# A change to a kernel

A Trainium2 kernel in raw Bass. Each change is traced through the code before it is run; then its result is given, and at the end why.

## The reference

~~~python
import numpy as np
import jax
import jax.numpy as jnp
def _softmax(x, axis=-1):
    return jax.nn.softmax(x, axis=axis)
def _gelu(x):
    return jax.nn.gelu(x, approximate=True)
def _silu(x):
    return jax.nn.silu(x)
def _sigmoid(x):
    return jax.nn.sigmoid(x)
def _layernorm(x, axis=-1, eps=1e-05):
    m = jnp.mean(x, axis=axis, keepdims=True)
    v = jnp.var(x, axis=axis, keepdims=True)
    return (x - m) / jnp.sqrt(v + eps)
def _scatter_add(tgt, idx, src, axis=0):
    return tgt.at[idx].add(src)
def _segment_sum(src, seg, n):
    return jax.ops.segment_sum(src, seg, n)
kernel_name = 'mk_gnn_resnorm_d2_gnn_r8_27842c'
def setup_inputs(seed: int=0):
    np.random.seed(seed)
    _w = jnp.asarray
    def _rec_inputs():
        import jax
        import jax.numpy as jnp
        _gk = jax.random.key(seed)
        x = -0.0001006 + 1 * jax.random.normal(jax.random.fold_in(_gk, 1), (12500, 96), jnp.float32)
        src = jax.random.randint(jax.random.fold_in(_gk, 2), (200000,), 0, 12500, jnp.int32)
        dst = jax.random.randint(jax.random.fold_in(_gk, 3), (200000,), 0, 12500, jnp.int32)
        _o = jnp.argsort(dst, stable=True)
        src = src[_o]
        dst = dst[_o]
        edge_attr_17 = jax.random.uniform(jax.random.fold_in(_gk, 12), (200000, 17), jnp.float32, 0.0, 1)
        return (x, src, dst, edge_attr_17)
    x, src, dst, edge_attr_17 = _rec_inputs()
    def _L0_gnn_setup():
        import jax, jax.numpy as jnp
        import numpy as np
        N = 6250
        E = 100000
        D = 96
        ED = 17
        key = jax.random.key(seed)
        ks = jax.random.split(key, 12)
        x = jax.random.normal(ks[0], (N, D), dtype=jnp.float32)
        edge_index = jax.random.randint(ks[1], (2, E), 0, N, dtype=jnp.int64)
        edge_attr = jax.random.uniform(ks[2], (E, ED), dtype=jnp.float32)
        s = 1.0 / np.sqrt(ED)
        W1 = jax.random.uniform(ks[3], (D, ED), jnp.float32, -s, s)
        b1 = jax.random.uniform(ks[4], (D,), jnp.float32, -s, s)
        s = 1.0 / np.sqrt(D)
        W2 = jax.random.uniform(ks[5], (D, D), jnp.float32, -s, s)
        b2 = jax.random.uniform(ks[6], (D,), jnp.float32, -s, s)
        Ws = jax.random.uniform(ks[7], (D, D), jnp.float32, -s, s)
        bs = jax.random.uniform(ks[8], (D,), jnp.float32, -s, s)
        Wn = jax.random.uniform(ks[9], (D, D), jnp.float32, -s, s)
        bn = jax.random.uniform(ks[10], (D,), jnp.float32, -s, s)
        return {'x': x, 'edge_index': edge_index, 'edge_attr': edge_attr, 'W1': W1, 'b1': b1, 'W2': W2, 'b2': b2, 'Ws': Ws, 'bs': bs, 'Wn': Wn, 'bn': bn}
    _L0_gnn_all = _L0_gnn_setup()
    _L0_gnn_in = {k: v for k, v in _L0_gnn_all.items() if k in ('W1', 'b1', 'W2', 'b2', 'Ws', 'bs', 'Wn', 'bn')}
    del _L0_gnn_all
    def _L1_gnn_setup():
        import jax, jax.numpy as jnp
        import numpy as np
        N_NODES = 6250
        N_EDGES = 100000
        D_IN = 96
        D_HID = 96
        D_OUT = 96
        EPS = 1e-12
        def _sage_pool_layer(x, src, dst, Wp, bp, Ws, Wn, b, n_nodes):
            m = jax.nn.relu(x @ Wp + bp)
            msgs = m[src]
            agg = jax.ops.segment_max(msgs, dst, num_segments=n_nodes)
            agg = jnp.where(jnp.isfinite(agg), agg, 0.0)
            return x @ Ws + agg @ Wn + b
        def _l2norm(h):
            n = jnp.linalg.norm(h, axis=1, keepdims=True)
            return h / jnp.maximum(n, EPS)
        key = jax.random.key(seed)
        ks = jax.random.split(key, 16)
        x = jax.random.normal(ks[0], (N_NODES, D_IN), dtype=jnp.float32)
        src = jax.random.randint(ks[1], (N_EDGES,), 0, N_NODES)
        dst = jax.random.randint(ks[2], (N_EDGES,), 0, N_NODES)
        s = 1.0 / np.sqrt(D_IN)
        return {'x': x, 'src': src, 'dst': dst, 'Wp1': jax.random.normal(ks[3], (D_IN, D_IN), dtype=jnp.float32) * s, 'bp1': jnp.zeros((D_IN,), jnp.float32), 'Ws1': jax.random.normal(ks[4], (D_IN, D_HID), dtype=jnp.float32) * s, 'Wn1': jax.random.normal(ks[5], (D_IN, D_HID), dtype=jnp.float32) * s, 'b1': jnp.zeros((D_HID,), jnp.float32), 'Wp2': jax.random.normal(ks[6], (D_HID, D_HID), dtype=jnp.float32) * s, 'bp2': jnp.zeros((D_HID,), jnp.float32), 'Ws2': jax.random.normal(ks[7], (D_HID, D_OUT), dtype=jnp.float32) * s, 'Wn2': jax.random.normal(ks[8], (D_HID, D_OUT), dtype=jnp.float32) * s, 'b2': jnp.zeros((D_OUT,), jnp.float32)}
    _L1_gnn_all = _L1_gnn_setup()
    _L1_gnn_in = {k: v for k, v in _L1_gnn_all.items() if k in ('Wp1', 'bp1', 'Ws1', 'Wn1', 'b1', 'Wp2', 'bp2', 'Ws2', 'Wn2', 'b2')}
    del _L1_gnn_all
    return {'x': x, 'src': src, 'dst': dst, 'edge_attr_17': edge_attr_17, 'L0_gnn_W1': _L0_gnn_in['W1'], 'L0_gnn_b1': _L0_gnn_in['b1'], 'L0_gnn_W2': _L0_gnn_in['W2'], 'L0_gnn_b2': _L0_gnn_in['b2'], 'L0_gnn_Ws': _L0_gnn_in['Ws'], 'L0_gnn_bs': _L0_gnn_in['bs'], 'L0_gnn_Wn': _L0_gnn_in['Wn'], 'L0_gnn_bn': _L0_gnn_in['bn'], 'L1_gnn_Wp1': _L1_gnn_in['Wp1'], 'L1_gnn_bp1': _L1_gnn_in['bp1'], 'L1_gnn_Ws1': _L1_gnn_in['Ws1'], 'L1_gnn_Wn1': _L1_gnn_in['Wn1'], 'L1_gnn_b1': _L1_gnn_in['b1'], 'L1_gnn_Wp2': _L1_gnn_in['Wp2'], 'L1_gnn_bp2': _L1_gnn_in['bp2'], 'L1_gnn_Ws2': _L1_gnn_in['Ws2'], 'L1_gnn_Wn2': _L1_gnn_in['Wn2'], 'L1_gnn_b2': _L1_gnn_in['b2']}
def reference(x, src, dst, edge_attr_17, L0_gnn_W1, L0_gnn_b1, L0_gnn_W2, L0_gnn_b2, L0_gnn_Ws, L0_gnn_bs, L0_gnn_Wn, L0_gnn_bn, L1_gnn_Wp1, L1_gnn_bp1, L1_gnn_Ws1, L1_gnn_Wn1, L1_gnn_b1, L1_gnn_Wp2, L1_gnn_bp2, L1_gnn_Ws2, L1_gnn_Wn2, L1_gnn_b2):
    import jax
    import jax.numpy as jnp
    def _L0_gnn_ref(x, edge_index, edge_attr, W1, b1, W2, b2, Ws, bs, Wn, bn):
        import jax, jax.numpy as jnp
        import numpy as np
        N = 6250
        E = 100000
        D = 96
        ED = 17
        src, dst = (edge_index[0], edge_index[1])
        h = jax.nn.relu(edge_attr @ W1.T + b1)
        w = h @ W2.T + b2
        msg = w * x[src]
        agg = jax.ops.segment_sum(msg, dst, num_segments=x.shape[0])
        return jax.nn.relu(x @ Ws.T + bs + agg @ Wn.T + bn)
    def _L1_gnn_ref(x, src, dst, Wp1, bp1, Ws1, Wn1, b1, Wp2, bp2, Ws2, Wn2, b2):
        import jax, jax.numpy as jnp
        import numpy as np
        N_NODES = 6250
        N_EDGES = 100000
        D_IN = 96
        D_HID = 96
        D_OUT = 96
        EPS = 1e-12
        def _sage_pool_layer(x, src, dst, Wp, bp, Ws, Wn, b, n_nodes):
            m = jax.nn.relu(x @ Wp + bp)
            msgs = m[src]
            agg = jax.ops.segment_max(msgs, dst, num_segments=n_nodes)
            agg = jnp.where(jnp.isfinite(agg), agg, 0.0)
            return x @ Ws + agg @ Wn + b
        def _l2norm(h):
            n = jnp.linalg.norm(h, axis=1, keepdims=True)
            return h / jnp.maximum(n, EPS)
        n = x.shape[0]
        h = _sage_pool_layer(x, src, dst, Wp1, bp1, Ws1, Wn1, b1, n)
        h = jax.nn.relu(h)
        h = _l2norm(h)
        h = _sage_pool_layer(h, src, dst, Wp2, bp2, Ws2, Wn2, b2, n)
        h = _l2norm(h)
        return h
    edge_index = jnp.stack([src, dst])
    x = _layernorm(x + _L0_gnn_ref(x, edge_index, edge_attr_17, L0_gnn_W1, L0_gnn_b1, L0_gnn_W2, L0_gnn_b2, L0_gnn_Ws, L0_gnn_bs, L0_gnn_Wn, L0_gnn_bn), axis=-1)
    x = _layernorm(x + _L1_gnn_ref(x, src, dst, L1_gnn_Wp1, L1_gnn_bp1, L1_gnn_Ws1, L1_gnn_Wn1, L1_gnn_b1, L1_gnn_Wp2, L1_gnn_bp2, L1_gnn_Ws2, L1_gnn_Wn2, L1_gnn_b2), axis=-1)
    return x
_drawn_inputs = setup_inputs
def setup_inputs(seed=0):
    import zlib
    import numpy as np
    out = dict(_drawn_inputs(seed))
    spreads = {'L1_gnn_bp1': (0.0, 0.1),
     'L1_gnn_b1': (0.0, 0.1),
     'L1_gnn_bp2': (0.0, 0.1),
     'L1_gnn_b2': (0.0, 0.1)}
    factors = {}
    for name, (base, spread) in spreads.items():
        noise = np.random.default_rng([zlib.crc32(name.encode()), seed]).standard_normal(out[name].shape)
        drawn = base * np.exp(spread * noise) if base else spread * noise
        out[name] = jnp.asarray(drawn.astype(out[name].dtype))
    for name, factor in factors.items():
        out[name] = (out[name] * factor).astype(out[name].dtype)
    return out
~~~

## The kernel

This version passes the check below. Parts that the changes do not touch are left out, as marked.

~~~python
from contextlib import ExitStack
import numpy as np
import concourse.bass as bass
from concourse import mybir
ALU = mybir.AluOpType
ACT = mybir.ActivationFunctionType
AX = mybir.AxisListType
F32 = mybir.dt.float32
BF16 = mybir.dt.bfloat16
# ... lines 10 to 29 stand in the diff
assert CS * TURNS >= NBLK
# ... lines 31 to 36 stand in the diff
            return ctx.enter_context(nc.sbuf_tensor(name, shape, dt))
        def sem(name):
            return ctx.enter_context(nc.semaphore(name))
# ... lines 40 to 46 stand in the diff
                    for i in range(3)]
        x1_tab = nc.dram_tensor("x1_tab", (P, NBLK * D), F32).ap()
        src_idx = sb("src_idx", [P, 2, G], I32)
        ring = sb("ring", [P, 2, G, D])
        run = sb("run", [P, 2, G, D])
        dst_i = sb("dst_i", [P, T], I32)
        dst_hi_i = sb("dst_hi_i", [P, T], I32)
        dst_lo_i = sb("dst_lo_i", [P, T], I32)
        dst_hi = sb("dst_hi", [P, T], BF16)
        dst_lo = sb("dst_lo", [P, T], BF16)
        keep = sb("keep", [P, T])
        keep_b = sb("keep_b", [P, 2, G])
        zeros_w = sb("zeros_w", [P, P], BF16)
        iota_i = sb("iota_i", [P, P], I32)
        iota = sb("iota", [P, P], BF16)
        hot_hi = sb("hot_hi", [P, G, NBLK], BF16)
        hot_lo = sb("hot_lo", [P, G, P], BF16)
# ... lines 64 to 68 left out
        ident = sb("ident", [P, P])
# ... lines 70 to 91 left out
        end_idx = sb("end_idx", [P, NBLK + 2 * C], I32)
        end_slot = sb("end_slot", [P, 2, C], I32)
        agg = sb("agg", [P, 2, C, D])
        aggT = sb("aggT", [D, 2, C * P])
        self_in = sb("self_in", [P, 2, C, D])
        res_in = sb("res_in", [P, 2, C, D])
        t1 = sb("t1", [P, C, D])
        t2 = sb("t2", [P, C, D])
        sq = sb("sq", [P, C, D])
        stat = sb("stat", [P, 3, C])
        bn = sb("bn", [P, C, 6])
        mean_var = sb("mean_var", [P, C, 2])
        scratch = sb("scratch", [P, 2])
        node_new = sb("node_new", [P, 2, C, D])
        nodeT = sb("nodeT", [D1, 2, C * P])
        xT_sb = sb("xT_sb", [D + 2, CS * P])
        pre_sb = sb("pre_sb", [P, CS, D])
        m_sb = sb("m_sb", [P, 2, C, D])
# ... lines 110 to 113 left out
        eps_col = sb("eps_col", [P, 1])
        zero_col = sb("zero_col", [P, 1])
        zrow = sb("zrow", [1, D])
        ps = [ctx.enter_context(nc.psum_tensor(f"ps{i}", [P, 512], F32)) for i in range(8)]
        ps_h, ps_w, ps_hist, ps_pre = ps[0:2], ps[2:4], ps[4], ps[6]
        ps_t, ps_o, ps_ms = ps[0:2], ps[2:4], ps[4:8]
# ... lines 120 to 123 left out
        gathered = [[sem2(f"gathered{ph}_{s}_") for s in range(2)] for ph in range(3)]
# ... lines 125 to 127 left out
        h_ready, h_copied, w_ready, msg_done = sem("h_ready"), sem("h_copied"), sem("w_ready"), sem("msg_done")
        hot_ready, hist_added = sem("hot_ready"), sem("hist_added")
        consts_made, prep = sem("consts_made"), sem("prep")
        keep_copied = sem("keep_copied")
        ends_ready, rows_ready = sem("ends_ready"), sem("rows_ready")
        tables_ready = sem("tables_ready")
        last_T, carried, carry_ready, carry_back = sem("last_T"), sem("carried"), sem("carry_ready"), sem("carry_back")
        head_got, head_ready, head_put = sem("head_got"), sem("head_ready"), sem("head_put")
        hist_copied, hist_summed, end_step, end_ready = sem("hist_copied"), sem("hist_summed"), sem("end_step"), sem("end_ready")
        agg_gathered = sem2("agg_gathered")
        aggT_ready, aggT_copied = sem("aggT_ready"), sem("aggT_copied")
        o_ready, o_used = sem("o_ready"), sem("o_used")
        node_step, node_ready = sem("node_step"), sem("node_ready")
        var_in, std_ready = sem("var_in"), sem("std_ready")
        nodeT_ready, nodeT_copied = sem("nodeT_ready"), sem("nodeT_copied")
        ms_ready, m_copied, self_copied = sem("ms_ready"), sem("m_copied"), sem("self_copied")
        node_in, m_stored, self_stored, new_stored = sem2("node_in"), sem2("m_stored"), sem2("self_stored"), sem2("new_stored")
# ... lines 145 to 157 stand in the diff
        def _(sp):
            sp.sem_inc(step_done, 2 * G + 1)
            sp.sem_inc(h_copied, 2)
            sp.sem_inc(w_ready, 2)
            sp.sem_inc(msg_done, 2)
# ... lines 163 to 165 left out
            sp.sem_inc(nodeT_copied, 2)
            sp.sem_inc(aggT_copied, 2)
# ... lines 168 to 170 left out
            for s in range(2):
                for h in range(2):
                    sp.sem_inc(run_stored[s][h], 16)
                sp.sem_inc(m_stored[s], 16)
                sp.sem_inc(self_stored[s], 16)
                sp.sem_inc(new_stored[s], 16)
            for s in range(2):
                sp.dma_start(src_idx[:, s, :], src[:, s * G:(s + 1) * G]).then_inc(idx_loaded[s], 16)
# ... lines 179 to 181 left out
            for to, of in weights:
                sp.dma_start(to, of).then_inc(weights_loaded, 16)
            for s in range(2):
                sp.dma_start(ea_sb[:, s, :], ea[:, s, :]).then_inc(ea_loaded[s], 16)
            sp.dma_start(xT_sb[0:D, :], xT[:, 0:CS * P]).then_inc(xT_loaded, 16)
# ... lines 187 to 233 stand in the diff
                for s in range(2):
                    if ph:
                        sp.wait_ge(self_stored[s], half * ph + 16)
                    if ph == 2:
# ... lines 238 to 244 stand in the diff
        def _(pool):
            pool.memset(ones[:, :], 1.0).then_inc(prep, 1)
            pool.iota(iota_i[:, :], [[1, P]], base=0, channel_multiplier=0)
            pool.iota(head_base_i[:, :], [[1, 1]], base=-1, channel_multiplier=T)
            pool.wait_ge(prep, 1)
            pool.affine_select(out=ident[:, :], in_=ones[:, :], compare_op=ALU.is_equal, fill=0.0, base=0,
# ... lines 251 to 253 left out
            for ph in range(3):
                table = x_rows if ph == 0 else m_tab[ph - 1]
                if ph:
                    for s in range(2):
                        pool.wait_ge(m_stored[s], 16 * (NC // 2) * ph + 16)
                def gather(i, s, b):
# ... lines 260 to 270 stand in the diff
                pool.wait_ge(tables_ready, 1)
                pool.wait_ge(zero_stored, 16)
                pool.indirect_dma_start(head_rows[:, :], None, states,
                                        bass.IndirectOffsetOnAxis(head_idx[:, 0:1], 0)).then_inc(head_got, 16)
                pool.wait_ge(head_ready, ph + 1)
                pool.indirect_dma_start(states, bass.IndirectOffsetOnAxis(head_idx[:, 0:1], 0),
# ... lines 277 to 290 stand in the diff
            pe.wait_ge(tables_ready, 2)
            pe.wait_ge(consts_made, 1)
            pe.wait_ge(ends_ready, 1)
            for n in range(2):
                mm = nc.tensor.matmul(ps_ms[1][0:D, n * P:(n + 1) * P], ends_b[:, n, :], ident[:, :], start=True, stop=True)
            mm.then_inc(rows_ready, 1)
            def hidden(i, s, b, g):
                bank = (s * NG + g) % 2
                pe.wait_ge(h_copied, b * NG + (g + 1))
                nc.tensor.matmul(ps_h[bank][0:D, :], w1z_sb[:, g, :], ea_sb[:, s, :], start=True, stop=True
                                 ).then_inc(h_ready, 1)
            def weight(i, s, b, g):
                bank = (s * NG + g) % 2
                pe.wait_ge(h_copied, b * NG + (g + 3))
                pe.wait_ge(msg_done, b * NG + (g + 1))
                for q in range(GQ):
                    mm = nc.tensor.matmul(ps_w[bank][:, q * D:(q + 1) * D], hT[:, bank, q * P:(q + 1) * P],
                                          w2a_sb[:, :], start=True, stop=True)
# ... lines 309 to 321 stand in the diff
                if s == 0:
                    pe.wait_ge(xT_loaded, i * 16 + 16)
                    pe.wait_ge(pre_copied, i + 1)
                    for c in range(CS):
                        mm = nc.tensor.matmul(ps_pre[:, c * D:(c + 1) * D], xT_sb[:, c * P:(c + 1) * P], wsa_sb[:, :],
# ... lines 327 to 392 stand in the diff
                    nc.scalar.activation(hT[0:D, bank, :], ps_h[bank][0:D, :], ACT.Relu, bias=b1_sb[:, 0:1]
                                         ).then_inc(h_copied, 1)
                if s == 0:
# ... lines 396 to 452 stand in the diff
            def chain(ins):
# ... lines 454 to 457 left out
            chain(v.memset(run[:, 1, G - 1, :], 0.0))
            v.memset(zrow[:, :], 0.0).then_inc(zero_ready, 1)
            v.memset(zeros_w[:, :], 0.0)
            v.memset(eps_col[:, :], LN_EPS)
# ... lines 462 to 475 left out
            v.tensor_scalar(ends_b[:, 1, :], ones[:, 0:D], ends_f[:, 1:2], None, ALU.mult).then_inc(ends_ready, 1)
# ... lines 477 to 482 left out
            v.tensor_copy(iota[:, :], iota_i[:, :])
            chain(v.tensor_scalar(same_first[:, :], dst_i[:, :], ends_f[:, 0:1], None, ALU.is_equal))
            chain(v.tensor_reduce(head_n[:, :], same_first[:, :], AX.X, ALU.add))
            v.tensor_tensor(head_idx[:, :], head_n[:, :], head_base[:, :], ALU.add)
            dve.wait_ge(rows_ready, 1)
            chain(v.tensor_copy(last_row[:, :], ps_ms[1][0:D, P:2 * P]))
            v.tensor_tensor(cont_row[:, 1:P], ps_ms[1][0:D, 1:P], last_row[:, 0:P - 1], ALU.is_equal)
            chain(v.tensor_tensor(whole_row[:, :], ps_ms[1][0:D, 0:P], last_row[:, :], ALU.is_equal))
            chain(v.tensor_tensor(pass_row[:, :], whole_row[:, :], cont_row[:, :], ALU.mult))
# ... lines 492 to 523 stand in the diff
                dve.wait_ge(last_T, ph + 1)
                v.tensor_tensor_scan(carry[:, 1:P + 1], pass_row[:, :], ps_t[0][0:D, 0:P], 0.0, ALU.mult, merge
                                     ).then_inc(carried, 1)
                dve.wait_ge(carried, ph + 1)
                v.tensor_tensor(carry_in[:, :], cont_row[:, :], carry[:, 0:P], ALU.mult).then_inc(carry_ready, 1)
                if ph == 0:
                    dve.wait_ge(hist_summed, 1)
                    chain(v.tensor_tensor_scan(nodes_cum[:, :], ones[:, 0:NBLK], ps_ms[1][:, P:P + NBLK], 0.0, ALU.mult, ALU.add))
                    chain(v.tensor_tensor(end_a[:, :], nodes_cum[:, :], ps_ms[1][:, P:P + NBLK], ALU.subtract))
# ... lines 533 to 535 left out
                    chain(v.tensor_tensor(end_b[:, :], end_a[:, :], some[:, :], ALU.mult))
                    chain(v.tensor_scalar(end_idx[:, 0:NBLK], end_b[:, :], float(ZROW), None, ALU.add))
                for s in range(2):
                    v.tensor_copy(end_slot[:, s, :], end_idx[:, s * C:(s + 1) * C]).then_inc(end_ready, 1)
                dve.wait_ge(head_got, 16 * (ph + 1))
                dve.wait_ge(carry_back, ph + 1)
                v.tensor_tensor(head_fixed[:, :], ps_t[1][:, 0:D], head_rows[:, :], merge).then_inc(head_ready, 1)
                n_in = 32 if ph != 1 else 16
# ... lines 544 to 595 stand in the diff
                        dve.wait_ge(new_stored[s], i * 16 + (16 * (NC // 2) + 16))
# ... lines 597 to 603 stand in the diff
    a = {k: np.asarray(v) for k, v in inputs.items()}
    f32, i32 = np.float32, np.int32
# ... lines 606 to 614 stand in the diff
    for g in range(NG):
        w1z[g * ED:(g + 1) * ED, g] = a["L0_gnn_W1"].T
    w2a = np.concatenate([a["L0_gnn_W2"].T, a["L0_gnn_b2"][None]])
    wsa = np.concatenate([a["L0_gnn_Ws"].T, a["L0_gnn_bs"][None], a["L0_gnn_bn"][None]])
    wn = np.stack([a["L0_gnn_Wn"].T, a["L1_gnn_Wn1"], a["L1_gnn_Wn2"]], 1)
    wpsa = np.stack([np.concatenate([np.concatenate([a[f"L1_gnn_Wp{n}"], a[f"L1_gnn_bp{n}"][None]]),
                                     np.concatenate([a[f"L1_gnn_Ws{n}"], a[f"L1_gnn_b{n}"][None]])], 1) for n in (1, 2)], 1)
    arrays = {"src": src, "dst": dst, "ea": ea, "x_pm": x_pm, "xT": rows(x, TURNS * CS * P).T, "w1z": w1z,
# ... lines 623 to 631 left out
~~~

## The check

Each version is built for the chip and then run in the instruction-level simulator with its race detector on. The run must end, and the outputs must be finite and agree with the reference within bounds. A version can fail by a data race, a semaphore race, a deadlock, NaN or inf, wrong values, a read of memory that it has not written, or a refusal by the build. The simulator fills memory that was never written with NaN and refuses most reads of bytes that still belong to an earlier tile.

## Change 1, to the kernel above

~~~diff
--- before.py
+++ after.py
@@ -10,20 +10,25 @@
 I32 = mybir.dt.int32
 P = 128
 N, E, D, ED = 12500, 200000, 96, 17
+T = -(-E // P)
+EP = P * T
 G = 28
-NB = 56
-T = G * NB
-EP = P * T
-assert EP >= E and (P - 1) * T < E
+NB = -(-T // G)
+GL = T - (NB - 1) * G
+assert NB % 2 == 0
 GQ = 4
 NG = G // GQ
 assert NG * ED <= P
-PARTS = [(0, 16), (16, G)]
+HALF = 20
+assert HALF % GQ == 0 and HALF < GL
 NBLK = -(-N // P)
 NP = NBLK * P
 C = 7
-NC = NBLK // C
-assert NC * C == NBLK and NC % 2 == 0
+SHORT = [5, 4, 3, 2]
+SIZES = [C] * ((NBLK - sum(SHORT)) // C) + SHORT
+NC = len(SIZES)
+assert sum(SIZES) == NBLK and NC % 2 == 0
+PEEL = len(SHORT) // 2 + 1
 ZROW = EP
 TURNS = NB // 2
 CS = 4
@@ -31,6 +36,18 @@
 D1 = D + 1
 LN_EPS = 1e-5
 L2_EPS = 1e-12
+def parts(steps):
+    return [(0, HALF), (HALF, steps)]
+def steps_of(b):
+    return GL if among_last(b, NB, 1) else G
+def among_last(j, n, k):
+    return isinstance(j, int) and j >= n - k
+def size(j):
+    return SIZES[j] if isinstance(j, int) else C
+def start(j):
+    return sum(SIZES[:j]) if isinstance(j, int) else j * C
+def gathered_blocks(i, s, j):
+    return sum(SIZES[s:j:2]) if isinstance(j, int) else i * C
 def build(nc, src, dst, ea, x_rows, x_pm, xT, w1z, b1, w2a, wsa, wn, wpsa, out):
     with ExitStack() as ctx:
         def sb(name, shape, dt=F32):
@@ -40,7 +57,7 @@
         def sem2(name):
             return [sem(f"{name}{s}") for s in range(2)]
         states = nc.dram_tensor("states", (EP + 1, D), F32).ap()
-        states_v = states[0:EP, :].rearrange("(p b g) d -> p b (g d)", p=P, b=NB)
+        states_v = states[0:EP, :].rearrange("(p t) d -> p (t d)", p=P)
         m_tab = [nc.dram_tensor(f"m_tab{i}", (NP, D), F32).ap() for i in range(2)]
         m_tab_v = [m.rearrange("(k p) d -> p k d", p=P) for m in m_tab]
         self_tab = [nc.dram_tensor(f"self_tab{i}", (P, (TURNS * CS if i == 0 else NBLK) * D), F32).ap()
@@ -145,13 +162,13 @@
         pre_ready, pre_copied, pre_stored = sem("pre_ready"), sem("pre_copied"), sem("pre_stored")
         zero_ready, zero_stored = sem("zero_ready"), sem("zero_stored")
         block = ctx.enter_context(nc.Block())
-        def in_pairs(eng, n, body, last=None):
-            with eng.Fori(0, n // 2 - (last is not None)) as i:
+        def in_pairs(eng, n, body, peel):
+            with eng.Fori(0, n // 2 - peel) as i:
                 for s in range(2):
                     body(i, s, i * 2 + s)
-            if last is not None:
+            for i in range(n // 2 - peel, n // 2):
                 for s in range(2):
-                    last(n // 2 - 1, s, n - 2 + s)
+                    body(i, s, i * 2 + s)
         def flat(ap):
             return ap.rearrange("p c d -> p (c d)")
         @block.sync
@@ -187,47 +204,51 @@
             sp.wait_ge(zero_ready, 1)
             sp.dma_start(states[ZROW:ZROW + 1, :], zrow[:, :]).then_inc(zero_stored, 16)
             for ph in range(3):
-                def edge(i, s, b, load=True):
+                def edge(i, s, b):
+                    load = not among_last(b, NB, 2)
                     if load:
-                        for h, (g0, g1) in enumerate(PARTS):
+                        for h, (g0, g1) in enumerate(parts(G)):
                             sp.wait_ge(gathered[ph][s][h], i * (16 * (g1 - g0)) + 16 * (g1 - g0))
                         sp.dma_start(src_idx[:, s, :], src[:, bass.ds((b + 2) * G, G)]).then_inc(idx_loaded[s], 16)
-                    for h, (g0, g1) in enumerate(PARTS):
+                    for h, (g0, g1) in enumerate(parts(steps_of(b))):
                         sp.wait_ge(step_done, b * G + (ph * T + 2 * G + 1 + g1))
                         if load and ph == 0 and h == 1:
                             sp.wait_ge(w_ready, b * NG + NG + 2)
                             sp.dma_start(ea_sb[:, s, :], ea[:, bass.ds(b + 2, 1), :].rearrange("a b c -> a (b c)")
                                          ).then_inc(ea_loaded[s], 16)
-                        sp.dma_start(states_v[:, bass.ds(b, 1), g0 * D:g1 * D].rearrange("p b c -> p (b c)"),
+                        sp.dma_start(states_v[:, bass.ds(b * (G * D) + g0 * D, (g1 - g0) * D)],
                                      flat(run[:, s, g0:g1])).then_inc(run_stored[s][h], 16)
                     if ph == 0 and s == 0:
                         sp.wait_ge(pre_copied, i + 2)
                         sp.dma_start(self_tab[0][:, bass.ds(i * (CS * D), CS * D)], flat(pre_sb[:, :, :])).then_inc(pre_stored, 16)
                         if load:
                             sp.dma_start(xT_sb[0:D, :], xT[:, bass.ds((i + 1) * (CS * P), CS * P)]).then_inc(xT_loaded, 16)
-                in_pairs(sp, NB, edge, lambda i, s, b: edge(i, s, b, False))
+                in_pairs(sp, NB, edge, 1)
                 if ph < 2:
                     for s in range(2):
-                        for h, (g0, g1) in enumerate(PARTS):
-                            sp.wait_ge(gathered[ph][s][h], 16 * (g1 - g0) * TURNS)
+                        for h, (g0, g1) in enumerate(parts(G)):
+                            short = G - GL if s == 1 and h == 1 else 0
+                            sp.wait_ge(gathered[ph][s][h], 16 * ((g1 - g0) * TURNS - short))
                         sp.dma_start(src_idx[:, s, :], src[:, s * G:(s + 1) * G]).then_inc(idx_loaded[s], 16)
                 def load_nodes(s, j):
-                    sp.dma_start(flat(self_in[:, s]), self_tab[ph][:, bass.ds(j * (C * D), C * D)]).then_inc(node_in[s], 16)
+                    n, cols = size(j), bass.ds(start(j) * D, size(j) * D)
+                    sp.dma_start(flat(self_in[:, s, 0:n]), self_tab[ph][:, cols]).then_inc(node_in[s], 16)
                     if ph != 1:
                         x_in = x_pm if ph == 0 else x1_tab
-                        sp.dma_start(flat(res_in[:, s]), x_in[:, bass.ds(j * (C * D), C * D)]).then_inc(node_in[s], 16)
-                def node(i, s, j, load=True):
+                        sp.dma_start(flat(res_in[:, s, 0:n]), x_in[:, cols]).then_inc(node_in[s], 16)
+                def node(i, s, j):
+                    n, cols = size(j), bass.ds(start(j) * D, size(j) * D)
                     sp.wait_ge(node_ready, j + (ph * NC + 1))
-                    if load:
+                    if not among_last(j, NC, 2):
                         load_nodes(s, j + 2)
                     if ph != 1:
                         x_out = x1_tab if ph == 0 else out
-                        sp.dma_start(x_out[:, bass.ds(j * (C * D), C * D)], flat(node_new[:, s])).then_inc(new_stored[s], 16)
+                        sp.dma_start(x_out[:, cols], flat(node_new[:, s, 0:n])).then_inc(new_stored[s], 16)
                     if ph < 2:
                         sp.wait_ge(m_copied, j + (ph * NC + 2))
-                        sp.dma_start(m_tab_v[ph][:, bass.ds(j * C, C), :], m_sb[:, s]).then_inc(m_stored[s], 16)
+                        sp.dma_start(m_tab_v[ph][:, bass.ds(start(j), n), :], m_sb[:, s, 0:n]).then_inc(m_stored[s], 16)
                         sp.wait_ge(self_copied, j + (ph * NC + 2))
-                        sp.dma_start(self_tab[ph + 1][:, bass.ds(j * (C * D), C * D)], flat(self_out[:, s])).then_inc(self_stored[s], 16)
+                        sp.dma_start(self_tab[ph + 1][:, cols], flat(self_out[:, s, 0:n])).then_inc(self_stored[s], 16)
                 half = 16 * (NC // 2)
                 if ph == 0:
                     sp.wait_ge(pre_stored, 16 * TURNS + 16)
@@ -238,7 +259,7 @@
                         sp.wait_ge(new_stored[s], half + 16)
                 for s in range(2):
                     load_nodes(s, s)
-                in_pairs(sp, NC, node, lambda i, s, j: node(i, s, j, False))
+                in_pairs(sp, NC, node, PEEL)
             for s in range(2):
                 sp.wait_ge(new_stored[s], half * 2 + 16)
         @block.gpsimd
@@ -260,11 +281,11 @@
                     pool.wait_ge(idx_loaded[s], i * 16 + (ph * 16 * (NB // 2) + 16))
                     pool.wait_ge(step_done, b * G + (ph * T + G + 1))
                     pool.sem_inc(turn_begun, 1)
-                    for g in range(G):
+                    for g in range(steps_of(b)):
                         pool.indirect_dma_start(ring[:, s, g, :], None, table,
                                                 bass.IndirectOffsetOnAxis(src_idx[:, s, g:g + 1], 0)
-                                                ).then_inc(gathered[ph][s][g >= PARTS[1][0]], 16)
-                in_pairs(pool, NB, gather)
+                                                ).then_inc(gathered[ph][s][g >= HALF], 16)
+                in_pairs(pool, NB, gather, 1)
                 for s in range(2):
                     for h in range(2):
                         pool.wait_ge(run_stored[s][h], 16 * TURNS * (ph + 1) + 16)
@@ -277,14 +298,14 @@
                                         head_fixed[:, :], None).then_inc(head_put, 16)
                 pool.wait_ge(head_put, 16 * (ph + 1))
                 def node_gather(i, s, j):
-                    pool.wait_ge(end_ready, j + (ph * (NC + 2) + 1))
+                    pool.wait_ge(end_ready, j + (ph * NC + 1))
                     pool.wait_ge(aggT_copied, j + (ph * NC + 1))
                     pool.sem_inc(turn_begun, 1)
-                    for c in range(C):
+                    for c in range(size(j)):
                         pool.indirect_dma_start(agg[:, s, c, :], None, states,
                                                 bass.IndirectOffsetOnAxis(end_slot[:, s, c:c + 1], 0)
                                                 ).then_inc(agg_gathered[s], 16)
-                in_pairs(pool, NC, node_gather)
+                in_pairs(pool, NC, node_gather, PEEL)
         @block.tensor
         def _(pe):
             pe.wait_ge(weights_loaded, 16 * 6)
@@ -309,13 +330,14 @@
                 mm.then_inc(w_ready, 1)
             def edge(i, s, b):
                 pe.wait_ge(ea_loaded[s], i * 16 + 16)
+                groups = -(-steps_of(b) // GQ)
                 hidden(i, s, b, 0)
-                for g in range(1, NG):
+                for g in range(1, groups):
                     hidden(i, s, b, g)
                     weight(i, s, b, g - 1)
-                weight(i, s, b, NG - 1)
+                weight(i, s, b, groups - 1)
                 pe.wait_ge(hot_ready, b + 1)
-                for g in range(G):
+                for g in range(steps_of(b)):
                     mm = nc.tensor.matmul(ps_hist[:, 0:NBLK], hot_lo[:, g, :], hot_hi[:, g, :],
                                           start=False, stop=False, skip_group_check=True)
                 mm.then_inc(hist_added, 1)
@@ -327,66 +349,67 @@
                                               start=True, stop=True)
                     mm.then_inc(pre_ready, 1)
             nc.tensor.matmul(ps_hist[:, 0:NBLK], zeros_w[:, :], zeros_w[:, 0:NBLK], start=True, stop=False, skip_group_check=True)
-            in_pairs(pe, NB, edge)
+            in_pairs(pe, NB, edge, 1)
             pe.wait_ge(hist_copied, 1)
             nc.tensor.matmul(ps_ms[1][:, 0:NBLK], upper[:, :], hist[:, :], start=True, stop=True)
             nc.tensor.matmul(ps_ms[1][:, P:P + NBLK], ones[:, :], hist[:, :], start=True, stop=True).then_inc(hist_summed, 1)
             for ph in range(3):
                 pe.wait_ge(step_done, (ph + 1) * T + 2 * G + 1)
-                pe.transpose(ps_t[0][0:D, 0:P], run[:, 1, G - 1, :], ident[:, :]).then_inc(last_T, 1)
+                pe.transpose(ps_t[0][0:D, 0:P], run[:, 1, GL - 1, :], ident[:, :]).then_inc(last_T, 1)
                 pe.wait_ge(carry_ready, ph + 1)
                 pe.transpose(ps_t[1][:, 0:D], carry_in[:, :], ident[0:D, 0:D]).then_inc(carry_back, 1)
                 pe.wait_ge(head_ready, ph + 1)
                 def agg_transposes(i, s, j):
-                    pe.wait_ge(agg_gathered[s], i * (16 * C) + (ph * 16 * C * (NC // 2) + 16 * C))
+                    n = size(j)
+                    pe.wait_ge(agg_gathered[s], gathered_blocks(i, s, j) * 16 + (ph * sum(SIZES[s::2]) + n) * 16)
                     if ph < 2:
                         pe.wait_ge(nodeT_copied, j + (ph * NC + 1))
-                    for c in range(C):
+                    for c in range(n):
                         mm = pe.transpose(ps_t[c // 4][0:D, (c % 4) * P:(c % 4 + 1) * P], agg[:, s, c, :], ident[:, :])
                     mm.then_inc(aggT_ready, 1)
                 def agg_products(i, s, j):
                     pe.wait_ge(aggT_copied, j + (ph * NC + 3))
                     pe.wait_ge(o_used, j + (ph * NC + 1))
-                    for c in range(C):
+                    for c in range(size(j)):
                         mm = nc.tensor.matmul(ps_o[c // 4][:, (c % 4) * D:(c % 4 + 1) * D], aggT[:, s, c * P:(c + 1) * P],
                                               wn_sb[:, ph, :], start=True, stop=True)
                     mm.then_inc(o_ready, 1)
                 def node_transposes(i, s, j):
                     pe.wait_ge(node_ready, j + (ph * NC + 1))
-                    for c in range(C):
+                    for c in range(size(j)):
                         mm = pe.transpose(ps_t[c // 4][0:D, (c % 4) * P:(c % 4 + 1) * P], node_new[:, s, c, :], ident[:, :])
                     mm.then_inc(nodeT_ready, 1)
                 def node_products(i, s, j):
                     pe.wait_ge(nodeT_copied, j + (ph * NC + 3))
                     pe.wait_ge(m_copied, j + (ph * NC + 1))
                     pe.wait_ge(self_copied, j + (ph * NC + 1))
-                    for c in range(C):
+                    for c in range(size(j)):
                         mm = nc.tensor.matmul(ps_ms[c // 2][:, (c % 2) * 2 * D:(c % 2 + 1) * 2 * D],
                                               nodeT[:, s, c * P:(c + 1) * P], wpsa_sb[:, ph, :], start=True, stop=True)
                     mm.then_inc(ms_ready, 1)
                 def both(i, s, j):
+                    ahead = not among_last(j, NC, 2)
                     node_transposes(i, s, j)
-                    agg_transposes(i + 1, s, j + 2)
+                    if ahead:
+                        agg_transposes(i + 1, s, j + 2)
                     node_products(i, s, j)
-                    agg_products(i + 1, s, j + 2)
-                def nodes_only(i, s, j):
-                    node_transposes(i, s, j)
-                    node_products(i, s, j)
+                    if ahead:
+                        agg_products(i + 1, s, j + 2)
                 def agg_only(i, s, j):
                     agg_transposes(i, s, j)
                     agg_products(i, s, j)
                 if ph < 2:
                     for s in range(2):
                         agg_only(0, s, s)
-                    in_pairs(pe, NC, both, nodes_only)
+                    in_pairs(pe, NC, both, PEEL)
                 else:
-                    in_pairs(pe, NC, agg_only)
+                    in_pairs(pe, NC, agg_only, PEEL)
         @block.scalar
         def _(act):
             act.wait_ge(weights_loaded, 16 * 6)
             act.wait_ge(tables_ready, 2)
             def edge(i, s, b):
-                for g in range(NG):
+                for g in range(-(-steps_of(b) // GQ)):
                     bank = (s * NG + g) % 2
                     act.wait_ge(h_ready, b * NG + (g + 1))
                     act.wait_ge(w_ready, b * NG + (g + 1))
@@ -396,57 +419,62 @@
                     act.wait_ge(pre_ready, i + 1)
                     act.wait_ge(pre_stored, i * 16 + 16)
                     nc.scalar.activation(flat(pre_sb[:, :, :]), ps_pre[:, 0:CS * D], ACT.Copy).then_inc(pre_copied, 1)
-            in_pairs(act, NB, edge)
+            in_pairs(act, NB, edge, 1)
             for ph in range(3):
-                def root(j, eps):
-                    act.wait_ge(var_in, j)
-                    nc.scalar.activation(stat[:, 1, :], root_in(eps), ACT.Sqrt, bias=eps[:, 0:1]).then_inc(std_ready, 1)
-                def root_in(eps):
-                    return mean_var[:, :, 1] if eps is eps_col else stat[:, 0, :]
+                def root(count, j, eps):
+                    n = size(j)
+                    of = mean_var[:, 0:n, 1] if eps is eps_col else stat[:, 0, 0:n]
+                    act.wait_ge(var_in, count)
+                    nc.scalar.activation(stat[:, 1, 0:n], of, ACT.Sqrt, bias=eps[:, 0:1]).then_inc(std_ready, 1)
+                def copy_blocks(to, n):
+                    for c0 in range(0, n, 4):
+                        c1 = min(n, c0 + 4)
+                        last = nc.scalar.activation(to[:, c0 * P:c1 * P], ps_t[c0 // 4][0:D, 0:(c1 - c0) * P], ACT.Copy)
+                    return last
                 def copy_agg(i, s, j):
                     act.wait_ge(aggT_ready, j + (ph * NC + 1))
-                    nc.scalar.activation(aggT[:, s, 0:4 * P], ps_t[0][0:D, :], ACT.Copy)
-                    nc.scalar.activation(aggT[:, s, 4 * P:C * P], ps_t[1][0:D, 0:(C - 4) * P], ACT.Copy).then_inc(aggT_copied, 1)
+                    copy_blocks(aggT[:, s, :], size(j)).then_inc(aggT_copied, 1)
+                    if not among_last(j, NC, 2):
+                        nc.scalar.activation(end_slot[:, s, :], end_idx[:, bass.ds(start(j + 2), C)], ACT.Copy
+                                             ).then_inc(end_ready, 1)
                 def copy_nodes(i, s, j):
                     act.wait_ge(nodeT_ready, j + (ph * NC + 1))
-                    nc.scalar.activation(nodeT[0:D, s, 0:4 * P], ps_t[0][0:D, :], ACT.Copy)
-                    nc.scalar.activation(nodeT[0:D, s, 4 * P:C * P], ps_t[1][0:D, 0:(C - 4) * P], ACT.Copy).then_inc(nodeT_copied, 1)
+                    copy_blocks(nodeT[0:D, s, :], size(j)).then_inc(nodeT_copied, 1)
                 def copy_products(i, s, j):
                     act.wait_ge(ms_ready, j + (ph * NC + 1))
                     act.wait_ge(m_stored[s], i * 16 + (ph * 16 * (NC // 2) + 16))
-                    ms = [ps_ms[q][:, 0:min(2, C - 2 * q) * 2 * D].rearrange("p (w d) -> p w d", d=2 * D) for q in range(4)]
-                    for q in range(4):
-                        last = nc.scalar.activation(m_sb[:, s, 2 * q:min(2 * q + 2, C), :], ms[q][:, :, 0:D],
+                    n = size(j)
+                    banks = range(-(-n // 2))
+                    ms = [ps_ms[q][:, 0:min(2, n - 2 * q) * 2 * D].rearrange("p (w d) -> p w d", d=2 * D) for q in banks]
+                    for q in banks:
+                        last = nc.scalar.activation(m_sb[:, s, 2 * q:min(2 * q + 2, n), :], ms[q][:, :, 0:D],
                                                     ACT.Relu, bias=zero_col[:, 0:1])
                     last.then_inc(m_copied, 1)
                     act.wait_ge(self_stored[s], i * 16 + (ph * 16 * (NC // 2) + 16))
-                    for q in range(4):
-                        last = nc.scalar.activation(self_out[:, s, 2 * q:min(2 * q + 2, C), :], ms[q][:, :, D:2 * D], ACT.Copy)
+                    for q in banks:
+                        last = nc.scalar.activation(self_out[:, s, 2 * q:min(2 * q + 2, n), :], ms[q][:, :, D:2 * D], ACT.Copy)
                     last.then_inc(self_copied, 1)
                 if ph < 2:
                     eps = eps_col if ph == 0 else zero_col
                     def both(i, s, j):
                         copy_nodes(i, s, j)
-                        copy_agg(i + 1, s, j + 2)
-                        root(j + (ph * NC + 2), eps)
-                        copy_products(i, s, j)
-                    def tail(i, s, j):
-                        copy_nodes(i, s, j)
-                        if j < NC - 1:
-                            root(j + (ph * NC + 2), eps)
+                        if not among_last(j, NC, 2):
+                            copy_agg(i + 1, s, j + 2)
+                        if not among_last(j, NC, 1):
+                            root(j + (ph * NC + 2), j + 1, eps)
                         copy_products(i, s, j)
                     copy_agg(0, 0, 0)
                     copy_agg(0, 1, 1)
-                    root(ph * NC + 1, eps)
-                    in_pairs(act, NC, both, tail)
+                    root(ph * NC + 1, 0, eps)
+                    in_pairs(act, NC, both, PEEL)
                 else:
-                    def roots(i, s, j, ahead=True):
-                        if ahead:
+                    def roots(i, s, j):
+                        if not among_last(j, NC, 1):
                             copy_agg(i + s, 1 - s, j + 1)
-                        root(j * 2 + (2 * NC + 1), zero_col)
-                        root(j * 2 + (2 * NC + 2), eps_col)
+                        root(j * 2 + (2 * NC + 1), j, zero_col)
+                        root(j * 2 + (2 * NC + 2), j, eps_col)
                     copy_agg(0, 0, 0)
-                    in_pairs(act, NC, roots, lambda i, s, j: roots(i, s, j, j < NC - 1))
+                    in_pairs(act, NC, roots, PEEL)
         @block.vector
         def _(dve):
             done = [0]
@@ -492,32 +520,35 @@
             for ph in range(3):
                 merge = ALU.add if ph == 0 else ALU.max
                 def edge(i, s, b):
+                    steps = steps_of(b)
                     dve.wait_ge(step_done, b * G + (ph * T + G + 1))
-                    v.tensor_scalar(keep_b[:, s, :], keep[:, bass.ds(b * G, G)], 0.0, None, ALU.add).then_inc(keep_copied, 1)
+                    v.tensor_scalar(keep_b[:, s, 0:steps], keep[:, bass.ds(b * G, steps)], 0.0, None, ALU.add).then_inc(keep_copied, 1)
                     if ph == 0:
                         dve.wait_ge(hist_added, b + 1)
-                        v.tensor_tensor(hot_hi[:, :, :], iota[:, 0:NBLK].unsqueeze(1).to_broadcast([P, G, NBLK]),
-                                        dst_hi[:, bass.ds(b * G, G)].unsqueeze(2).to_broadcast([P, G, NBLK]), ALU.is_equal)
-                        v.tensor_tensor(hot_lo[:, :, :], iota[:, :].unsqueeze(1).to_broadcast([P, G, P]),
-                                        dst_lo[:, bass.ds(b * G, G)].unsqueeze(2).to_broadcast([P, G, P]), ALU.is_equal
+                        v.tensor_tensor(hot_hi[:, 0:steps, :], iota[:, 0:NBLK].unsqueeze(1).to_broadcast([P, steps, NBLK]),
+                                        dst_hi[:, bass.ds(b * G, steps)].unsqueeze(2).to_broadcast([P, steps, NBLK]),
+                                        ALU.is_equal)
+                        v.tensor_tensor(hot_lo[:, 0:steps, :], iota[:, :].unsqueeze(1).to_broadcast([P, steps, P]),
+                                        dst_lo[:, bass.ds(b * G, steps)].unsqueeze(2).to_broadcast([P, steps, P]), ALU.is_equal
                                         ).then_inc(hot_ready, 1)
                     dve.wait_ge(keep_copied, b + (ph * NB + 1))
-                    for g in range(G):
-                        for h, (g0, g1) in enumerate(PARTS):
+                    for g in range(steps):
+                        for h, (g0, g1) in enumerate(parts(steps)):
                             if g == g0:
-                                dve.wait_ge(gathered[ph][s][h], i * (16 * (g1 - g0)) + 16 * (g1 - g0))
+                                full = parts(G)[h][1] - g0
+                                dve.wait_ge(gathered[ph][s][h], i * (16 * full) + 16 * (g1 - g0))
                                 dve.wait_ge(run_stored[s][h], i * 16 + (ph * 16 * TURNS + 16))
                         if ph == 0 and g % GQ == 0:
-                            n = g // GQ
+                            n, g_end = g // GQ, min(g + GQ, steps)
                             dve.wait_ge(w_ready, b * NG + (n + 3))
-                            v.tensor_tensor(flat(ring[:, s, g:g + GQ]), ps_w[(s * NG + n) % 2][:, 0:GQ * D],
-                                            flat(ring[:, s, g:g + GQ]), ALU.mult).then_inc(msg_done, 1)
+                            v.tensor_tensor(flat(ring[:, s, g:g_end]), ps_w[(s * NG + n) % 2][:, 0:(g_end - g) * D],
+                                            flat(ring[:, s, g:g_end]), ALU.mult).then_inc(msg_done, 1)
                             dve.wait_ge(msg_done, b * NG + (n + 3))
                         before = run[:, s, g - 1, :] if g else run[:, 1 - s, G - 1, :]
                         dve.wait_ge(step_done, b * G + (ph * T + 2 * G + 1 + g))
                         v.scalar_tensor_tensor(run[:, s, g, :], before, keep_b[:, s, g:g + 1], ring[:, s, g, :],
                                                ALU.mult, merge).then_inc(step_done, 1)
-                in_pairs(dve, NB, edge)
+                in_pairs(dve, NB, edge, 1)
                 if ph == 0:
                     dve.wait_ge(hist_added, NB + 1)
                     v.tensor_copy(hist[:, :], ps_hist[:, 0:NBLK]).then_inc(hist_copied, 1)
@@ -544,52 +575,54 @@
                 base_in = [0, 32 * (NC // 2), 48 * (NC // 2)][ph]
                 n_steps = [4, 5, 7][ph]
                 base_steps = [0, 4 * NC, 9 * NC][ph]
-                def first(i, s, j):
-                    at = [0]
+                def node(i, s, j):
+                    at, n = [0], size(j)
                     def link(ins):
                         at[0] += 1
                         ins.then_inc(node_step, 1)
                         dve.wait_ge(node_step, j * n_steps + (base_steps + at[0]))
                     def wide(k):
-                        return stat[:, k, :].unsqueeze(2).to_broadcast([P, C, D])
-                    def layer_norm(out_ap, n):
-                        for c in range(C):
+                        return stat[:, k, 0:n].unsqueeze(2).to_broadcast([P, n, D])
+                    def layer_norm(out_ap, count):
+                        for c in range(n):
                             last = v.bn_stats(bn[:, c, :], t1[:, c, :])
                         link(last)
                         v.memset(scratch[:, 1:2], 0.0)
-                        for c in range(C):
+                        for c in range(n):
                             last = v.bn_aggr(mean_var[:, c, :], bn[:, c, :])
                         last.then_inc(var_in, 1)
-                        dve.wait_ge(std_ready, n)
-                        link(v.reciprocal(stat[:, 2, :], stat[:, 1, :]))
-                        for c in range(C):
+                        dve.wait_ge(std_ready, count)
+                        link(v.reciprocal(stat[:, 2, 0:n], stat[:, 1, 0:n]))
+                        for c in range(n):
                             last = v.tensor_scalar(out_ap[:, c, :], t1[:, c, :], mean_var[:, c, 0:1], stat[:, 2, c:c + 1],
                                                    ALU.subtract, ALU.mult)
                         last.then_inc(node_ready, 1)
-                    def l2_scale(n):
-                        link(v.tensor_tensor(sq[:, :, :], t2[:, :, :], t2[:, :, :], ALU.mult))
-                        v.tensor_reduce(stat[:, 0, :], sq[:, :, :], AX.X, ALU.add).then_inc(var_in, 1)
-                        dve.wait_ge(std_ready, n)
-                        link(v.tensor_scalar(stat[:, 0, :], stat[:, 1, :], L2_EPS, None, ALU.max))
-                        link(v.reciprocal(stat[:, 2, :], stat[:, 0, :]))
+                    def l2_scale(count):
+                        link(v.tensor_tensor(sq[:, 0:n, :], t2[:, 0:n, :], t2[:, 0:n, :], ALU.mult))
+                        v.tensor_reduce(stat[:, 0, 0:n], sq[:, 0:n, :], AX.X, ALU.add).then_inc(var_in, 1)
+                        dve.wait_ge(std_ready, count)
+                        link(v.tensor_scalar(stat[:, 0, 0:n], stat[:, 1, 0:n], L2_EPS, None, ALU.max))
+                        link(v.reciprocal(stat[:, 2, 0:n], stat[:, 0, 0:n]))
                     dve.wait_ge(o_ready, j + (ph * NC + 1))
-                    v.tensor_scalar(end_slot[:, s, :], end_idx[:, bass.ds((j + 2) * C, C)], 0, None, ALU.add).then_inc(end_ready, 1)
                     dve.wait_ge(node_in[s], i * n_in + (base_in + n_in))
                     before = t2 if ph == 2 else t1
-                    v.tensor_tensor(flat(before[:, 0:4]), ps_o[0][:, 0:4 * D], flat(self_in[:, s, 0:4]), ALU.add)
-                    link(v.tensor_tensor(flat(before[:, 4:C]), ps_o[1][:, 0:(C - 4) * D], flat(self_in[:, s, 4:C]), ALU.add))
+                    for c0 in range(0, n, 4):
+                        c1 = min(n, c0 + 4)
+                        last = v.tensor_tensor(flat(before[:, c0:c1]), ps_o[c0 // 4][:, 0:(c1 - c0) * D],
+                                               flat(self_in[:, s, c0:c1]), ALU.add)
+                    link(last)
                     v.memset(scratch[:, 0:1], 0.0).then_inc(o_used, 1)
                     if ph == 0:
-                        link(v.scalar_tensor_tensor(t1[:, :, :], t1[:, :, :], 0.0, res_in[:, s], ALU.max, ALU.add))
+                        link(v.scalar_tensor_tensor(t1[:, 0:n, :], t1[:, 0:n, :], 0.0, res_in[:, s, 0:n], ALU.max, ALU.add))
                         dve.wait_ge(new_stored[s], i * 16 + 16)
                         layer_norm(node_new[:, s], j + 1)
                     elif ph == 1:
-                        link(v.tensor_scalar(t2[:, :, :], t1[:, :, :], 0.0, None, ALU.max))
+                        link(v.tensor_scalar(t2[:, 0:n, :], t1[:, 0:n, :], 0.0, None, ALU.max))
                         l2_scale(j + (NC + 1))
-                        v.tensor_tensor(node_new[:, s], t2[:, :, :], wide(2), ALU.mult).then_inc(node_ready, 1)
+                        v.tensor_tensor(node_new[:, s, 0:n], t2[:, 0:n, :], wide(2), ALU.mult).then_inc(node_ready, 1)
                     else:
                         l2_scale(j * 2 + (2 * NC + 1))
-                        for c in range(C):
+                        for c in range(n):
                             last = v.scalar_tensor_tensor(t1[:, c, :], t2[:, c, :], stat[:, 2, c:c + 1], res_in[:, s, c, :],
                                                           ALU.mult, ALU.add)
                         link(last)
@@ -597,7 +630,7 @@
                         layer_norm(node_new[:, s], j * 2 + (2 * NC + 2))
                     assert at[0] == n_steps
                     dve.wait_ge(node_ready, j + (ph * NC + 1))
-                in_pairs(dve, NC, first)
+                in_pairs(dve, NC, node, PEEL)
 def kernel(**inputs):
     from concourse import bacc
     from concourse.bass_utils import run_bass_kernel_spmd
@@ -606,9 +639,12 @@
     def rows(x, n, fill=0):
         pad = np.full((n - x.shape[0],) + x.shape[1:], fill, x.dtype)
         return np.concatenate([x, pad])
-    src = rows(a["src"], EP).reshape(P, T)
+    def steps(x):
+        x = x.reshape((P, T) + x.shape[1:])
+        return np.concatenate([x, np.zeros((P, NB * G - T) + x.shape[2:], x.dtype)], 1)
+    src = steps(rows(a["src"], EP))
     dst = rows(a["dst"], EP, NP).reshape(P, T)
-    ea = rows(a["edge_attr_17"], EP).reshape(P, NB, NG, GQ, ED).transpose(2, 4, 1, 3, 0).reshape(NG * ED, NB, GQ * P)
+    ea = steps(rows(a["edge_attr_17"], EP)).reshape(P, NB, NG, GQ, ED).transpose(2, 4, 1, 3, 0).reshape(NG * ED, NB, GQ * P)
     x = rows(a["x"], NP)
     x_pm = x.reshape(NBLK, P, D).transpose(1, 0, 2).reshape(P, NBLK * D)
     w1z = np.zeros((NG * ED, NG, D), f32)
~~~

### Trace

1. The diff in order.
 - Constants: `T`=ceil(200000/128)=1563, `EP`=200064, `NB`=ceil(1563/28)=56, `GL`=1563-1540=23, `HALF`=20. `NBLK`=98, `SIZES`=twelve 7s then 5,4,3,2 (84+14=98), `NC`=16, `PEEL`=3.
 - Helpers: `parts`, `steps_of`, `among_last`, `size`, `start`, `gathered_blocks` return loop values for a symbolic j and exact ones for an int.
 - `states_v`: now `p (t d)`.
 - `in_pairs`: a peel count, the same body everywhere.
 - SP: `run` and node DMAs sized per block; `gathered` waits.
 - Pool: 23 gathers in the last block, `size(j)` node gathers, new `end_ready` base.
 - PE: `groups`, histogram count, `run[:, 1, GL - 1, :]`, `agg_gathered` thresholds, `ahead`.
 - ACT: `copy_blocks`, the `end_slot` refill moved here from DVE, sized `root`, `copy_products`.
 - DVE: `steps`, `full`, `g_end`, sized node work.
 - Host: `steps` pads `src` and `ea` to 1568 columns.

2. Loop splits. Edge loops use peel 1: `Fori` covers i=0..26 (b=0..53), and Python covers b=54,55. `steps_of(54)`=28 and `steps_of(55)`=23, so a symbolic b always means 28. Node loops use peel 3: `Fori` covers i=0..4 (j=0..9), peeled j=10..15. The furthest symbolic look-ahead is j+2=11, and `SIZES[11]`=7. `start(11)`=77 agrees with 11*7. The symbolic answers are therefore true wherever they are used.

3. `step_done`. It begins at 57 and gains 55*28+23=1563 a phase, which is `T`. The DVE step wait is `b * G + (ph * T + 2 * G + 1 + g)`; at b=55, g=22 this is ph*T+57+1562, and the PE wait for `(ph + 1) * T + 2 * G + 1` is met exactly. SP at b=55 uses g1=20 and 23, both reached.

4. Does the short last block weaken a reuse wait across phases? At b=0, ph=1, `step_done >= T+29` means T-28 steps, but block 54 ends at step T-23, so its last five steps are not covered by that wait. For Pool's `ring` write, the earlier `run_stored` wait of `16 * TURNS * (ph + 1) + 16` covers all 28 stores of each half, including block 54's. For DVE's `keep_b[:, 0]` write, the `last_T` wait follows PE's wait for all T steps. Both uses are ordered.

5. `gathered`. Half 0 gains 320 a block; half 1 gains 128, and 48 in block 55. DVE waits for `i * (16 * full) + 16 * (g1 - g0)`, with full=8: at i=27, 27*128+48=3504. Pool supplied the same. SP before reloading indices waits for 16*(8*28-5)=3504 for s=1, h=1, since G-GL=5. The other three sums are 8960 or 3584, all reached. `src_idx` loads reach column 1568, the padded width of `src`.

6. Message groups. In block 55 `groups`=6 on PE and ACT, and DVE starts groups at g=0,4,..,20: six. `g_end`=23 for the last, so the product is over 3*96 columns. PE still makes four products there; the hidden input comes from zero-padded `ea`, so all is written and finite. 20 is a multiple of 4, so no group reads past its gathered half. Thresholds `b * NG + ...` stay right, as every earlier block gives 7. SP's `w_ready` wait for NG+2 is under `load`, thus b<=53 only.

7. Stale predecessor. `before` at b=0, g=0 is `run[:, 1, G - 1, :]`. In ph=0 that is the memset zero. In ph=1 it is step 27 of block 53, since block 55 stops at 22, where formerly it was the row's last step. Both are states of the previous phase, finite, and neither is the proper predecessor of step 0, so column 0 of `keep` has to discard either one. The lines forming `keep` are left out. The true last step, `run[:, 1, 22]`, is what PE transposes for the carry. Block 55's own predecessor is `run[:, 0, 27]` of block 54, a full block.

8. State addresses. Block 55: 55*2688=147840, plus 1920 gives 149760, plus 288 gives 150048=1563*96. The rows end exactly at the partition's end. `ZROW`=200064 is the extra row. Padding edges carry node 12544, whose high part 98 is outside `iota[:, 0:NBLK]`, so they enter no histogram count.

9. `end_slot`, now written by two engines. DVE gives two increments a phase; ACT's `copy_agg` gives one for j=0..13: 16=`NC`, matching `j + (ph * NC + 1)`. Could an ACT increment stand in for DVE's second at threshold 2? ACT's first needs `aggT_ready`, which needs gather 0. Pool reaches gather 0 only after `head_ready`, which DVE issues after both copies; the Trainium skill's PSUM page makes its queue strict FIFO. So both DVE increments precede. Next phase: could DVE overtake ACT's j=13 increment? Gather 15 waits for that increment, and DVE's last node waits for `o_ready` 15, which follows that gather. Ordered.

10. Data on `end_slot`. ACT overwrites slot s for j+2 after `aggT_ready` for j, which follows all gathers of j through `agg_gathered`; the offsets are no longer in use. Columns reach `start(15)`+7=103 within 112, and the old code read to 112. ACT reading int32 through fp32: values up to 200064 are below 2^24, hence exact. ACT has both SBUF ports, so the operand placement is legal.

11. `agg_gathered`. Even sizes sum to 50, odd to 48. At ph=0, j=12: blocks before are 42, n=5, threshold 47*16=752, equal to Pool's total. At ph=1, j=0: (50+7)*16=912. At j=15, ph=2: (42+4+96+2)*16=2304=3*48*16. All are exact.

12. Progress. ACT `both(j)` does `copy_nodes(j)`, `copy_agg(j+2)`, `root` for j+1, `copy_products(j)`. Gather j+2 needs `end_ready` from `copy_agg(j)` and `aggT_copied` through j, both earlier. PE's `agg_transposes(j+2)` needs `nodeT_copied` through j, done. `root` for j+1 needs DVE's node j+1, whose `o_ready` came in the previous PE turn. At j=14,15 the look-ahead to j+2 stops on PE, ACT and SP alike. In phase 2 `copy_agg` is called for 0..15, with `root` counts 2j+33 and 2j+34 matching DVE. No cycle appears.

13. Small blocks. n=5 uses `ps_t[0:2]` and three `ps_ms` banks; n=4,3,2 use `ps_t[0]`. PE, ACT and DVE divide by the same 4 or 2, so every read column was written. `root` takes `size(j + 1)` for its own node: 5 at j=11. `link` counts remain 4, 5, 7, as the add loop links once.

14. Weighing. No threshold, slice or order fails on the printed lines. The riskiest new access is ACT's refill of `end_slot`, ordered by `agg_gathered` before it and `end_ready` after it; the stale `before` depends on unseen `keep`. The forecast is a pass.

Verdict before the run: it passes the check (chance of passing: 85 in 100).

### Result

The version gave wrong values.

~~~text
output 0 (12500, 96): relative error 5.937e-02 (under 2e-2 is asked for); farthest at (11785, 28): -2.1072030067443848 for -0.0870329812169075
~~~

## Trying a fix

Output row 11785 is node block 92 (92*128 = 11776). Change 1 puts blocks 89 to 92 in turn j=13, since `start(13)` is 84+5 = 89. In phases 0 and 1 ACT's `both` calls `copy_agg(i + 1, s, j + 2)`, and the refill inside takes `start(j + 2)` again: a reach of j+4. `PEEL`=3 leaves j=9 symbolic, so turn 13 gets columns from 13*7 = 91. Pool then gathers blocks 91 onward for nodes of 89 to 92, and the aggregates are wrong. Phase 2 reaches only j+3 = 12, where 84 is right. With these sizes, a repair by peeling must keep every symbolic `start` at turn 12 or below. One more peeled pair ends the loop at j=7, reaching 11. The other printed look-aheads reach at most j+2; changing `PEEL` keeps all engines' splits alike.

~~~diff
--- before.py
+++ after.py
@@ -29,5 +29,5 @@
 NC = len(SIZES)
 assert sum(SIZES) == NBLK and NC % 2 == 0
-PEEL = len(SHORT) // 2 + 1
+PEEL = len(SHORT) // 2 + 2
 ZROW = EP
 TURNS = NB // 2
~~~

With four peeled pairs the symbolic turns are j=0..7, and the furthest refill asks for turn 11, where 77 columns agree. Turn 13 is now asked for from the integer j=9 and gets column 89. Semaphore totals do not move, because peeled turns 8 and 9 still have seven blocks and the integer formulas equal the symbolic ones there. More unrolled instructions are the only new load; a second value fault hidden under this one is the remaining risk. Chance of passing: 94 in 100.

The patched version passed the check.

The run confirms that a fourth peeled pair ends the wrong values in the simulator; the patched version was not run on a chip. It cures the fault: the refill now asks for the true columns, and no wait is added. It gives up one more rolled pair, turns 8 and 9, on every engine that uses `PEEL`. No other printed line needs mending. The helper `start` is no more general than before, so a further look-ahead would need `PEEL` recounted.

## Why change 1 failed

The deciding rule comes from the code: a symbolic `start` is plain multiplication, true only up to the first short block, so the sum of all look-aheads from the last symbolic turn has to stay at or below it. The old kernel read `(j + 2) * C` with every block of size `C`, so the product was exact. The offset is fixed arithmetic, so a chip would gather the same wrong rows (not run).

The trace in hindsight. Step 2 went wrong: "The furthest symbolic look-ahead is j+2=11", and from it "The symbolic answers are therefore true wherever they are used." It assumed that each look-ahead is taken once, while `copy_agg` adds its own to the one it is handed. Comparing `j * C` with `sum(SIZES[:j])` at the nested reach would have shown the fault before the run.

Step 10 examined that very refill, but checked only its order, dtype, ports and last column ("Columns reach `start(15)`+7=103"), not which columns each trip selects. Step 12 quoted `copy_agg(j+2)` for its waits alone. Step 14's "No threshold, slice or order fails" falls with step 2. Its doubt about `before` has no support in the results; the patched version has that line unchanged. The semaphore counts in steps 3, 5, 9 and 11 recount correctly.

To carry over. When uneven block sizes are hidden behind a helper that returns a uniform formula for a symbolic index, add up the look-aheads through every nested call on each engine. Compare the formula with the true prefix sum at the last symbolic trip.
